# A change to a kernel

A Trainium2 kernel in raw Bass. Each change is traced through the code before it is run; then its result is given, and at the end why.

## The kernel

This version passes the check below. Parts that the changes do not touch are left out, as marked.

~~~python
import concourse.bass as bass
from concourse import mybir
from contextlib import ExitStack
P = 128
EPS = 1e-05
def macaron_kernel(nc, x, context, Wq, Wk, Wv, Wout, bout, gate_w, gate_b, expert_bias, w1, b1, w2, b2, out):
    fp32, f32r, i32, bf16, fp16 = (mybir.dt.float32, mybir.dt.float32r, mybir.dt.int32, mybir.dt.bfloat16,
                                   mybir.dt.float16)
    ALU = mybir.AluOpType
    ACT = mybir.ActivationFunctionType
    AX = mybir.AxisListType
    ds = bass.ds
    N = x.shape[0] * x.shape[1]
    D = x.shape[2]
    T = N // P
    KEYS = context.shape[0] * context.shape[1]
    KC = KEYS // P
    C = context.shape[2]
    H = Wq.shape[1] // D
# ... lines 20 to 26 left out
    G = 4
# ... lines 28 to 33 left out
    R = 12
# ... lines 35 to 44 left out
    slots = nc.dram_tensor("slots", [(E * REGION + EMPTY) * P, ROW], fp32, kind="Internal").ap()
    slot_tiles = slots.rearrange("(j p) w -> p j w", p=P)
    ctx = ExitStack()
    with ctx:
        def sb(name, shape, dt, where=ctx):
            return where.enter_context(nc.sbuf_tensor(name, shape, dt))
# ... lines 51 to 54 left out
        W1H = sb("w1_hi", [P, E, F], fp16)
        W1L = sb("w1_lo", [P, E, F], fp16)
        W2RAW = sb("w2_raw", [P, E, FC, D], fp32)
        W2HL = sb("w2_hi_lo", [P, E, FC, 2, D], fp16)
        XSN = sb("slot_xn", [P, 2, D], fp32)
        XTH = sb("slot_xT_hi", [P, 2, P], fp16)
        XTL = sb("slot_xT_lo", [P, 2, P], fp16)
        PICK = sb("row_picks", [P, E, P], bf16)
        BIAS = sb("bias_planes", [P, F + D], bf16)
        MH = sb("m_hi", [P, H, KEYS], fp16)
        ML = sb("m_lo", [P, H, KEYS], fp16)
        VWH = sb("vw_hi", [P, H, KC, D], fp16)
        VWL = sb("vw_lo", [P, H, KC, D], fp16)
        MRAW = sb("m_raw", [P, H, KEYS], fp32)
        VWRAW = sb("vw_raw", [P, H, KC * D], fp32)
# ... lines 70 to 72 left out
        BEFORE = sb("before", [P, P], bf16)
# ... lines 74 to 104 left out
        SEL = sb("sel", [P, SLOTS, E], fp32)
        ONF = sb("ones_f", [P, 1], fp32)
        NM = sb("neg_max", [P, 4], fp32)
        NMS = sb("neg_max_unscaled", [P, 4], fp32)
        BOUND = sb("bounds", [P, 3], fp32)
        BEXP = sb("bound_exponents", [P, 3], i32)
        BEXF = sb("bound_exponents_f", [P, 3], fp32)
        BSUM = sb("bound_quarters", [P, 2], fp32)
        SCI = sb("scale_bits", [P, 2], i32)
        UNI = sb("unscale_bits", [P, 2], i32)
        SQW = sb("squares_of_ww", [P, 2], bf16)
        SQ2 = sb("squares_of_w2", [P, 3], bf16)
        WMAX = sb("w1_then_w2_largest_column", [P, 2], fp32)
        WEXP = sb("w1_then_w2_exponents", [P, 2], i32)
        WSCE = sb("w1_then_w2_scale_exponents", [P, 2], i32)
        WSCI = sb("w1_then_w2_scale_bits", [P, 2], i32)
        HSC = sb("h_scale", [P, 1], fp32)
        TOTAL = sb("rows_of_experts", [P, E], fp32)
        YUNE = sb("y_unscale_exponent", [P, 1], i32)
        YUNI = sb("y_unscale_bits", [P, 1], i32)
        SU = sb("row_sum", [P, 4], fp32)
        RI = sb("row_inv", [P, 4], fp32)
        with ExitStack() as prep:
            WSQ = sb("w_squares", [P, 8, F], bf16, prep)
            BIAS32 = sb("b1_b2_rows", [P, F + D], fp32, prep)
            WSQ_REST = sb("room_1", [P, 384], fp32, prep)
            GM = sb("gate_w_mean", [E, 2], fp32, prep)
            GB = sb("gate_b", [P, E], fp32, prep)
            EB = sb("expert_bias", [P, E], fp32, prep)
            OHA = sb("onehot_first", [P, T, E], bf16, prep)
            SUMS = sb("onehot_sums", [P, 2, E], bf16, prep)
            LG0 = sb("logits_first", [P, HALF, E], fp32, prep)
            MX0 = sb("row_max_first", [P, HALF], fp32, prep)
            RANK = sb("rank", [P, HALF], fp32, prep)
            RNI = sb("rank_int", [P, 2, HALF], i32, prep)
            LOF = sb("rank_low", [P, T], fp16, prep)
            HIF = sb("rank_high_rows", [P, T], fp32, prep)
            SWT = sb("start_by_tile", [P, T, E], fp32, prep)
            SIDF = sb("first_slot_of_row", [P, T], fp32, prep)
            SIDX = sb("slot_of_row", [P, T], fp16, prep)
            IOT = sb("iota_h", [P, P], fp16, prep)
            VALF = sb("row_number", [P, T], fp32, prep)
            VAL = sb("row_code", [P, T], fp16, prep)
            OHLX = sb("onehot_low_rest", [P, CH, P], fp16, prep)
            ISF = sb("row_of_slot_f", [P, 3, SLOTS], fp32, prep)
            GWR = sb("gate_w", [E, D], fp32, prep)
            BN0 = sb("bn_first", [P, CH, 6], fp32, prep)
            CTX = sb("ctx", [P, KC, C], fp32, prep)
            CM = sb("ctx_mean", [C, 2], fp32, prep)
            CTXT = sb("ctxT", [C, KEYS], fp32, prep)
            CTXK = sb("ctxT_sharp", [C, KEYS], fp32, prep)
# ... lines 156 to 170 stand in the diff
        OHS = [XNB[:, :, :].rearrange("p s q -> p (s q)").bitcast(fp16)[:, c * CH * SLOTS:(c + 1) * CH * SLOTS]
               .rearrange("p (t j) -> p t j", t=CH) for c in range(NCH)]
        WQR, WKR, WVR, WOR = (HEADS[0:n, k, :].rearrange("p (h q) -> p h q", h=H) for k, n in enumerate((P, C, C, P)))
        MSC, VSC = (SCI[:, k:k + 1].bitcast(fp32) for k in range(2))
        MUN, VUN = (UNI[:, k:k + 1].bitcast(fp32) for k in range(2))
        SQUARES = [MH[0:C, 2 * k:2 * k + 2, :].rearrange("c h k -> c (h k)").bitcast(bf16)
                   .rearrange("c (h d) -> c h d", h=H) for k in range(2)]
        WW = ML[0:C, :, :].rearrange("c h k -> c (h k)").bitcast(fp32).rearrange("c (h s d) -> c h s d", h=H, s=2)
        CTXSQ = VWH[0:C, 0, :, :].rearrange("p c d -> p (c d)").bitcast(bf16)
        W2H, W2L = (W2HL[:, :, :, k, :] for k in range(2))
        W1S, W2S = (WSCI[:, k:k + 1].bitcast(fp32) for k in range(2))
        YUN = YUNI[:, :].bitcast(fp32)
        OHL = [XS[:, :, :].rearrange("p r w -> p (r w)").bitcast(fp16)[:, c * CH * P:(c + 1) * CH * P]
               .rearrange("p (t q) -> p t q", t=CH) for c in range(NCH - 1)] + [OHLX[:, :, :]]
        BK = [ctx.enter_context(nc.psum_tensor(f"bank{i}", [P, 512], fp32)) for i in range(8)]
        W2_PARTS = [range(0, 3), range(3, 6), range(6, E)]
        x_in = [sem(f"x_in{k}") for k in range(NCH)]
        gate_in, small_in, bout_in, ctx_in = sem("gate_w_in"), sem("small_in"), sem("bout_in"), sem("ctx_in")
        attw_in = [sem(f"attw_in{k}") for k in range(2)]
        w1_in, w2_in = [sem(f"w1_in{k}") for k in range(E // 2)], [sem(f"w2_in{k}") for k in range(len(W2_PARTS))]
        xs_out = sem("x_stats_out")
        memsets, consts_ready, fill_ready = sem("memsets"), sem("consts_ready"), sem("fill_ready")
        gate_scale_step, gate_ps, gate_ready = sem("gate_bias_and_weights_then_scales"), sem("gate_ps"), sem("gate_ready")
        w1_hi, w1_lo, w2_hi, w2_lo = sem("w1_hi"), sem("w1_lo"), sem("w2_hi"), sem("w2_lo")
        w_squares, w2_squares = sem("w1_b1_squares"), sem("w2_squares")
        w_sums_ps, w_scale_step, s_yhi = sem("w1_b1_w2_sums_ps"), sem("w_scale_step"), sem("y_hi_added")
        totals_kept = sem("totals_kept")
        bias_zero, bias_in, bias_step, bias_scaled = (sem("bias_zero"), sem("bias_in"), sem("bias_planes_step"),
                                                      sem("b1_then_b2_scaled"))
        w2_lo_pool = sem("w2_lo_by_pool")
        head_kept, head_hi = sem("m_then_vw_kept"), sem("m_then_vw_hi")
        ctxT_norms_ps, ctxT_squares, ctx_mean, ctxK_ready = (sem("ctxT_then_norms_ps"), sem("ctxT_then_squares"), sem("ctx_mean_ready"),
                                                    sem("ctxT_sharp_ready"))
        wT_ps, wT_ready, ww_ps, ww_ready = sem("wT_ps"), sem("wT_ready"), sem("ww_ps"), sem("ww_ready")
        m_ps, vw_ps = sem("m_ps"), sem("vw_ps")
        m_lo, vw_lo = sem("m_lo"), sem("vw_scaled_then_lo")
        neg_max_ready = sem("neg_max_unscaled_ready")
        pool_passed = sem("pool_passed")
        x_bn, x_agg, x_ve, x_rstd, x_shift = (sem("x_bn"), sem("x_mean_var"), sem("x_var_eps"), sem("x_rstd"),
                                              sem("x_shift"))
        x_T, xT_kept, x_logits = sem("x_T"), sem("xT_kept"), sem("x_logits")
        pick_step, picked, sums_ready = sem("pick_step"), sem("picked"), sem("sums_ready")
        rank0_ps, rank0_step, low_ready = sem("rank0_ps"), sem("rank0_step"), sem("onehot_low_ready")
        place_step, place_ready, place_ps, islot_ready = (sem("place_step"), sem("place_ready"), sem("place_ps"),
                                                          sem("row_of_slot_ready"))
        packed_ready = sem("packed_row_ready")
        ln_bn, ln_agg, ln_ve, ln_rstd, ln_shift, ln_xn, ln_T = (
            sem(n) for n in ("ln_bn", "ln_agg", "ln_ve", "ln_rstd", "ln_shift", "ln_xn", "ln_T"))
        xn_first = sem("xn_first_half")
        x2_bn, x2_agg, x2_ve, x2_rstd, x2_shift = (sem("x2_bn"), sem("x2_mean_var"), sem("x2_var_eps"),
                                                   sem("x2_rstd"), sem("x2_shift"))
        x2_T, x2T_kept, x2_logits = sem("x2_T"), sem("x2T_kept"), sem("x2_logits")
        onehot_step, onehot_ready, sum_ready = sem("onehot_step"), sem("onehot_ready"), sem("sum_ready")
        rank_ps, ranked, pos_step, pos_ready = sem("rank_ps"), sem("ranked"), sem("pos_step"), sem("pos_ready")
        sorted_rows = [sem(f"sorted_rows{k}") for k in range(2)]
        total_ps = sem("total_ps")
        table_step = [sem(f"table_step{r}") for r in range(2)]
        routed = sem("routed")
        tail_ready, tail_filled = sem("tail_ready"), sem("tail_filled")
        slot_in = [sem(f"slot_in{k}") for k in range(R)]
        x1_out = sem("x1_out")
        pool_moved = [sem(f"slot_gathered_then_scattered{k}") for k in range(R)]
        s_xn, s_xT, s_xhi, s_xlo, s_h, s_hhi, s_hlo, s_y, s_fin = (
            sem(n) for n in
            ("slot_xn_ready", "slot_xT_ps", "slot_xT_hi_ready", "slot_xT_lo_ready", "hT_ps", "hT_hi_ready",
             "hT_lo_ready", "y_ps", "slot_done"))
        x1_in = [sem("x1_first"), sem("x1_rest"), sem("x1_last")]
        xT_hi, xT_lo = sem("xT_hi_ready"), sem("xT_lo_ready")
        scores, neg_max, probs, row_inv, normed = (sem("scores"), sem("neg_max_ready"), sem("probs_ready"),
                                                   sem("row_inv_ready"), sem("probs_normed"))
        pT_ps, pT_hi, pT_lo, av = sem("probsT_ps"), sem("probsT_hi_ready"), sem("probsT_lo_ready"), sem("av_done")
        o_kept, oT_ps, x2_ready = sem("o_kept"), sem("oT_ps"), sem("x2_ready")
# ... lines 243 to 249 stand in the diff
        BEFORE_FFN = H - 2
        LOGITS, RANKS0, RANKS, TOTALS = 0, P, 0, 64
        TOTAL_BANK, PLACE_BANK, RANK_BANK = 1, 0, 7
        EARLY_GROUP = NG - 3
        EARLY = (EARLY_GROUP + 1) * G - (E - 1)
        LATE = SLOTS - EARLY
        BATCHES = [*range(0, EARLY, BATCH), *range(EARLY, SLOTS, BATCH)]
        W1_SUMS, W1_SQUARES = E + 1, E + 1
        W_SUMS_BANK, W1_PLACE, W2_PLACE = 1, slice(F // 2, F), slice(F // 4, F // 4 + 3)
        W1_SQUARES_AT = {0: [0, 1], 1: [2, 3], 2: [4, 5], 3: [6, 7]}
        WEIGHTS_SUMMED, WEIGHTS_SCALED, PICKS_MADE = 2, 7, 5
        CTX_SQUARED, CTX_NORMED, WW_SQUARED = 2, 3, 5
        CTX_SUMMED, WW_SUMMED = 2, 3
        GATE_STEPS, SCALED = 5, 12
        ROW_STEP, STAT_STEP, LOGIT_STEP, RANK_STEP = 1, 2, 4, 7
        SCALES_AT, NORMS = 8, 3 * P
        LEAST_EXP = 77
        M_QUARTERS, V_QUARTERS = 4 * 1 - 14 + 1, 1
        EMPTY_LINKS, EARLY_LINKS = 12, 13
        def router_bank(g, step=0):
            if g < NG - 1:
                return RANK_BANK
            return 5 + step if step <= STAT_STEP else (step - 1) % 2
        def rounds(slot, first=0):
            for n in range(first, UNITS + LAG_AV):
                slot(n)
        def score_bank(u):
            return BK[u % 2] if u < FIRST_UNITS else BK[(6, 0, 1)[(u - FIRST_UNITS) % 3]]
        def turn_bank(job):
            return 4 + job % 2 if job else 1
        def unit(u):
            return 0 <= u < UNITS
        def after(n, s, back):
            g = n // HG - back
            return [g] if n % HG == s and 0 <= g < NG else []
        def ahead(n, s):
            return after(n, s, -1)
        def tiles(step, lags, first=0):
            for m in range(first, SLOTS + lags):
                step(m)
        def wait_rows(eng, r, j):
            eng.wait_ge(s_fin, SLOTS * r + j + 1)
        def h_bank(j):
            return BK[2 + j % 4]
        def live(m, lag):
            return 0 <= m - lag < SLOTS
        def users(k):
            return (SLOTS - 1 - k) // R + 1
        registers = [0]
        def register_of(eng, at, top):
            registers[0] += 1
            reg = eng.alloc_register(f"loaded{registers[0]}")
            eng.reg_load(reg, at)
# ... lines 303 to 328 left out
        def split_at(m, lag):
            k, odd = divmod(m - lag - SPLIT_STEP, 2)
            return [divmod(k, 2)] if not odd and 0 <= k < 2 * H else []
# ... lines 332 to 336 left out
        def _(sp):
# ... lines 338 to 344 left out
            def load_heads(k):
                hs = slice(H // 2 * k, H // 2 * (k + 1))
                sp.dma_start(WQR[:, hs, :], Wq.rearrange("d (h q) -> d h q", h=H)[:, hs, :]).then_inc(attw_in[k], 16)
                sp.dma_start(WKR[:, hs, :], Wk.rearrange("c (h q) -> c h q", h=H)[:, hs, :]).then_inc(attw_in[k], 16)
                sp.dma_start(WVR[:, hs, :], Wv.rearrange("c (h q) -> c h q", h=H)[:, hs, :]).then_inc(attw_in[k], 16)
                sp.dma_start(WOR[:, hs, :], Wout.rearrange("(h p) q -> p h q", h=H)[:, hs, :]).then_inc(attw_in[k], 16)
# ... lines 351 to 412 left out
        def _(pool):
# ... lines 414 to 453 left out
            for c in range(NCH):
                own = slice(CH * c, CH * c + CH)
# ... lines 456 to 478 left out
            def vw_low(h):
# ... lines 480 to 484 left out
                apart(pool, pool_passed)
                pool.tensor_tensor(VWL[:, h, :, :].rearrange("p c d -> p (c d)"), VWRAW[:, h, :],
                                   VWH[:, h, :, :].rearrange("p c d -> p (c d)"), ALU.subtract)\
                    .then_inc(vw_lo, 1)
            def w2_low(e):
                done = 2 * e
                pool.wait_ge(w2_hi, e + 1)
                apart(pool, pool_passed)
                pool.tensor_scalar(W2RAW[:, e, :, :], W2RAW[:, e, :, :], W2S, 1.0, ALU.mult, ALU.mult)\
                    .then_inc(w2_lo_pool, 1)
                pool.wait_ge(w2_lo_pool, done + 1)
                apart(pool, pool_passed)
                pool.tensor_tensor(W2L[:, e, :, :], W2RAW[:, e, :, :], W2H[:, e, :, :], ALU.subtract)\
                    .then_inc(w2_lo_pool, 1)
            LEAD = 8
            for j in range(LEAD):
                gather(j)
            for j in range(SLOTS):
                gather(j + LEAD)
                if j in POOL_LOWS:
                    w2_low(j)
                for h, part in split_at(j + 5, 1):
                    if part == 1:
                        vw_low(h)
                if j == MOMENTS_AT - 4:
                    ln_power(0)
            def x2_power(g):
                own = slice(G * g, G * g + G)
                pool.wait_ge(x2_ve, g + 1)
                apart(pool, pool_passed)
                pool.tensor_tensor(ROWS[:, own, RSTD], ROWS[:, own, RSTD], NHALF[:, 0:G], ALU.pow)\
                    .then_inc(x2_rstd, 1)
            def sort_tile(g, i):
                if i == 0:
                    pool.wait_ge(pos_ready, g + 1)
                    pool.wait_ge(x2_shift, g + 1)
                    apart(pool, pool_passed)
                pool.indirect_dma_start(slots, bass.IndirectOffsetOnAxis(ap=POS[g % 2][:, i:i + 1], axis=0),
                                        ROWS[:, G * g + i, :], None).then_inc(sorted_rows[g % 2], 16)
            def slot(n):
                if n and unit(n - 1):
                    u = n - 1
                    pool.wait_ge(row_inv, u + 1)
                    apart(pool, pool_passed)
                    pool.tensor_scalar(PR[:, u % 4, :], PR[:, u % 4, :], RI[:, u % 4:u % 4 + 1], 2.0 ** P_BITS,
                                       ALU.mult, ALU.mult).then_inc(normed, 1)
                for g in ahead(n, 12):
                    ln_power(g)
                for i in range(G):
                    for g in after(n, 6 + 2 * i, 2):
                        sort_tile(g, i)
                for g in after(n, 28, 1):
                    x2_power(g)
            rounds(slot)
            for i in range(1, G):
                sort_tile(NG - 2, i)
            def step(m):
                if m == STAT_STEP:
                    x2_power(NG - 1)
                if RANK_STEP < m <= RANK_STEP + G // 2:
                    for i in range(2):
                        sort_tile(NG - 1, 2 * (m - RANK_STEP - 1) + i)
                if live(m, 6):
                    j = m - 6
                    wait_rows(pool, 1, j)
                    apart(pool, pool_passed)
                    pool.indirect_dma_start(
                        out_rows, bass.IndirectOffsetOnAxis(ap=XS[:, j % R, ID:ID + 1].bitcast(i32), axis=0),
                        XS[:, j % R, 0:D], None, bounds_check=N - 1, oob_is_err=False).then_inc(pool_moved[j % R], 16)
            tiles(step, 6)
        @block.scalar
        def _(act):
            act.dma_start(GWR[:, :], gate_w).then_inc(gate_in, 16)
            act.dma_start(GB[:, :], gate_b.partition_broadcast(P)).then_inc(small_in, 16)
            act.dma_start(EB[:, :], expert_bias.partition_broadcast(P)).then_inc(small_in, 16)
            act.dma_start(CTX[:, :, :], context.rearrange("b m c -> (b m) c").rearrange("(k p) c -> p k c", p=P))\
                .then_inc(ctx_in, 16)
            act.wait_ge(bias_zero, 1)
            for k in PLANES:
                act.dma_start(BIAS32[k:k + E, 0:F], b1).then_inc(bias_in, 16)
                act.dma_start(BIAS32[k:k + E, F:F + D], b2).then_inc(bias_in, 16)
            def xT_keep(q):
                act.wait_ge(x_T, q + 1)
                if q >= 2:
                    act.wait_ge(x_logits, q - 1)
                act.activation(XTC[q % 2], BK[XT_BANK[q % 2]][:, :], ACT.Copy).then_inc(xT_kept, 1)
            def wT_evac(h):
                act.wait_ge(wT_ps, h + 1)
                if h:
                    act.wait_ge(ww_ps, h)
                act.activation(WT[:, :], BK[WT_BANK][:, 0:P + 2 * C], ACT.Copy).then_inc(wT_ready, 1)
            def ww_evac(h):
                act.wait_ge(ww_ps, h + 1)
                act.activation(WW[:, h, :, :].rearrange("c s d -> c (s d)"), BK[WW_BANK][0:C, 0:2 * D], ACT.Copy)\
                    .then_inc(ww_ready, 1)
            def keep(h, part):
                act.wait_ge((m_ps, vw_ps)[part], h + 1)
                act.activation((MRAW, VWRAW)[part][:, h, :], BK[(M_BANK, VW_BANK)[part][h]][:, :], ACT.Copy)\
                    .then_inc(head_kept, 1)
            def head_high(h, part):
                act.wait_ge(head_kept, 2 * h + part + 1)
                if h == 0 and part == 0:
                    act.wait_ge(gate_scale_step, SCALED)
                if part == 0:
                    act.activation(MH[:, h, :], MRAW[:, h, :], ACT.Copy, scale=MSC).then_inc(head_hi, 1)
                else:
                    act.activation(VWH[:, h, :, :].rearrange("p c d -> p (c d)"), VWRAW[:, h, :], ACT.Copy, scale=VSC)\
                        .then_inc(head_hi, 1)
            def ww_square(part):
                act.wait_ge(ww_ready, H)
# ... lines 595 to 602 left out
            def w1_square(e):
                act.wait_ge(w1_in[e // 2], 16 * 2)
                square(e, slice(0, P), W1RAW[:, e, :])
            def b1_square():
                act.wait_ge(bias_in, 16 * 2 * len(PLANES))
                square(E, slice(0, E), BIAS32[0:E, 0:F])
# ... lines 609 to 614 left out
            def bias_high(k):
                own = slice(PLANES[k], P)
# ... lines 617 to 639 left out
            act.activation(MRAW[:, H - 1, :], BK[VW_BANK[0]][:, :], ACT.Square, accum_out=BOUND[:, 2:3])\
# ... lines 641 to 643 left out
            def head(h):
                keep(h, 0)
                keep(h, 1)
                if h + 1 < H:
                    ww_evac(h + 1)
                if h + 2 < H:
# ... lines 650 to 687 left out
                        j = m - 2
                        act.wait_ge(s_h, SLOTS * r + j + 1)
                        if j >= 3:
                            act.wait_ge(s_y, SLOTS * r + j - 2)
                        act.activation(HTH[:, j % 3, :], h_bank(j)[:, :], ACT.Relu).then_inc(s_hhi, 1)
                    if live(m, 0):
                        act.wait_ge(s_xT, SLOTS * r + m + 1)
                        if m >= 2:
                            act.wait_ge(s_h, SLOTS * r + m - 1)
                        act.activation(XTH[:, m % 2, :], BK[m % 2][:, 0:P], ACT.Copy, scale=2.0 ** SX_BITS)\
                            .then_inc(s_xhi, 1)
                    if live(m, -1):
                        slot_norm(m + 1)
                    if r == 0 and m == 0:
                        w2_high(1)
                    if r == 1 and m == STAT_STEP + 1:
                        x2T_evac(NG - 1)
                    if r == 0 and m < 2:
                        head(BEFORE_FFN + m)
                    if r == 0 and m in (2, 3):
                        ww_square(m - 2)
                    if r == 0 and m in W2_HIGHS:
                        for e in W2_HIGHS[m]:
                            w2_high(e)
                    if r == 0:
                        for h, part in split_at(m, 0):
                            head_high(h, part)
                    if r == 0 and m == NORM_AT:
                        ln_norm(0, range(G // 2, G))
                    if r == 0 and m == KEEP_AT:
                        ln_keep(0, turn_bank(0))
                    if r == 0 and m > SCORES_AT:
                        slot(m - SCORES_AT - 1)
                slot_norm(0)
                if r == 0:
                    w2_high(0)
                step(0)
                if r == 1:
                    o_evac(NG - 1)
                tiles(step, 5, 1)
            def slot(n):
                if unit(n):
                    act.wait_ge(neg_max, n + 1)
                    act.activation(NMS[:, n % 4:n % 4 + 1], NM[:, n % 4:n % 4 + 1], ACT.Copy, scale=MUN)\
                        .then_inc(neg_max_ready, 1)
                    act.wait_ge(neg_max_ready, n + 1)
                    if n >= 4:
                        act.wait_ge(pT_ps, n - 3)
                    act.activation(PR[:, n % 4, :], score_bank(n)[:, :], ACT.Exp, bias=NMS[:, n % 4:n % 4 + 1],
                                   scale=MUN, accum_out=SU[:, n % 4:n % 4 + 1]).then_inc(probs, 1)
# ... lines 738 to 746 stand in the diff
                    for g in ahead(n, 14 + i):
# ... lines 748 to 754 stand in the diff
            def o_evac(g):
                if g == 0:
                    act.wait_ge(bout_in, 16)
                act.wait_ge(av, HG * (g + 1))
                if g:
                    act.wait_ge(x2_logits, g)
                act.activation(XNT[:, :], BK[4 + g % 2][:, :], ACT.Identity, bias=BO[:, 0:1], scale=VUN)\
                    .then_inc(o_kept, 1)
            def x2T_evac(g):
                act.wait_ge(x2_T, g + 1)
                act.wait_ge(oT_ps, g + 1)
                act.activation(XNT[:, :], BK[router_bank(g, STAT_STEP)][:, :], ACT.Copy).then_inc(x2T_kept, 1)
            experts(0)
            rounds(slot, SLOTS + 4 - SCORES_AT)
            experts(1)
        @block.vector
        def _(dve):
            v = nc.vector
            def x_stats(c):
                dve.wait_ge(x_in[c], 16)
                if c:
                    dve.wait_ge(x_agg, c)
                for i in range(CH):
                    last = v.bn_stats(BN0[:, i, :], ROWS[:, CH * c + i, 0:D])
                last.then_inc(x_bn, 1)
            def x_moments(c):
                dve.wait_ge(x_bn, c + 1)
                for i in range(CH):
                    last = v.bn_aggr(ROWS[:, CH * c + i, SHIFT:SHIFT + 2], BN0[:, i, :])
                last.then_inc(x_agg, 1)
                dve.wait_ge(x_agg, c + 1)
                own = ROWS[:, CH * c:CH * c + CH, RSTD]
                v.tensor_scalar(own, own, EPS, None, ALU.add).then_inc(x_ve, 1)
            def shift_of(rows_):
                return v.scalar_tensor_tensor(out=ROWS[:, rows_, SHIFT], in0=ROWS[:, rows_, SHIFT], scalar=-1.0,
                                              in1=ROWS[:, rows_, RSTD], op0=ALU.mult, op1=ALU.mult)
            def x_shift_of(c):
                dve.wait_ge(x_rstd, c + 1)
                shift_of(slice(CH * c, CH * c + CH)).then_inc(x_shift, 1)
            def gate_weights():
                dve.wait_ge(gate_in, 16)
                v.tensor_reduce(GM[:, 0:1], GWR[:, :], AX.X, ALU.add).then_inc(gate_scale_step, 1)
                dve.wait_ge(gate_scale_step, 1)
                v.tensor_scalar(GM[:, 1:2], GM[:, 0:1], -1.0 / D, None, ALU.mult).then_inc(gate_scale_step, 1)
                dve.wait_ge(gate_scale_step, 2)
                v.tensor_scalar(GWR[:, :], GWR[:, :], GM[:, 1:2], 1.0, ALU.add, ALU.mult).then_inc(gate_scale_step, 1)
            def gate_biases():
                dve.wait_ge(small_in, 32)
                v.tensor_tensor(GBEB[:, :], GB[:, :], EB[:, :], ALU.add).then_inc(gate_scale_step, 1)
                dve.wait_ge(consts_ready, 4)
# ... lines 805 to 807 left out
            def pick_rows(hf):
                own = slice(HALF * hf, HALF * hf + HALF)
# ... lines 810 to 833 left out
            def split_ranks(hf):
                own = slice(HALF * hf, HALF * hf + HALF)
# ... lines 836 to 891 left out
            def slot_onehots(c):
                own = slice(CH * c, CH * c + CH)
# ... lines 894 to 921 left out
            def blocks(first, n, i, after_):
                step, count = table_step[1], table_count[1]
                own = slice(first, first + n)
# ... lines 925 to 995 left out
            def bias_rest(k):
                own = slice(PLANES[k], P)
# ... lines 998 to 1101 left out
            def experts(r):
                def step(m):
# ... lines 1104 to 1149 left out
                    if r == 0 and m == KEEP_AT:
                        xT_low(0, turn_bank(0), slice(0, G * P))
# ... lines 1152 to 1193 left out
            def x2_shift_of(g):
                dve.wait_ge(x2_rstd, g + 1)
                shift_of(slice(G * g, G * g + G)).then_inc(x2_shift, 1)
# ... lines 1197 to 1201 left out
                k = g % 2
                mine = OH[k]
                for i in steps:
                    if i == 0:
                        dve.wait_ge(x2_logits, g + 1)
                        dve.wait_ge(x2_rstd, g + 1)
                    elif i < 7:
                        dve.wait_ge(onehot_step, CHAIN * g + i)
                    if i == 0:
                        v.tensor_tensor(lg, BK[router_bank(g, LOGIT_STEP)][:, 0:G * E].rearrange("p (t e) -> p t e", e=E),
                                        over(ROWS[:, G * g:G * g + G, RSTD]), ALU.mult).then_inc(onehot_step, 1)
                    elif i == 1:
                        v.tensor_tensor(lg, lg, bias(GBEB), ALU.add).then_inc(onehot_step, 1)
                    elif i == 2:
                        v.tensor_reduce(MX[:, :], lg, AX.X, ALU.max).then_inc(onehot_step, 1)
                    elif i == 3:
                        v.tensor_tensor(lg, lg, over(MX[:, :]), ALU.is_ge).then_inc(onehot_step, 1)
                    elif i == 4:
                        v.tensor_tensor(lg, lg, bias(PREF), ALU.mult).then_inc(onehot_step, 1)
                    elif i == 5:
                        v.tensor_reduce(MX[:, :], lg, AX.X, ALU.max).then_inc(onehot_step, 1)
                    elif i == 6:
                        v.tensor_tensor(mine[:, :, 1:1 + G].rearrange("p e t -> p t e"), lg, over(MX[:, :]),
                                        ALU.is_equal).then_inc(onehot_ready, 1)
                    elif i == 7:
                        dve.wait_ge(onehot_ready, g + 1)
                        with nc.allow_low_precision(reason="whole numbers up to T are exact"):
                            v.tensor_reduce(OH[1 - k][:, :, 0], mine[:, :, :], AX.X, ALU.add)\
                                .then_inc(sum_ready, 1)
            def positions(g, steps):
                k = g % 2
                for i in steps:
                    if i == 0:
                        dve.wait_ge(rank_ps, g + 1)
                        counted = BK[router_bank(g, RANK_STEP)][:, RANKS:RANKS + E * G]                            .rearrange("p (e t) -> p e t", e=E)
                        v.tensor_tensor(WRK[:, :, :], counted, OH[k][:, :, 1:1 + G], ALU.mult).then_inc(ranked, 1)
                    elif i == 1:
                        dve.wait_ge(ranked, g + 1)
                        v.tensor_reduce(POSF[:, :], WRK[:, :, :].rearrange("p e t -> p t e"), AX.X, ALU.add)\
                            .then_inc(pos_step, 1)
                    else:
                        dve.wait_ge(pos_step, g + 1)
                        if g >= 2:
                            dve.wait_ge(sorted_rows[k], 16 * G * (g // 2))
                        v.tensor_copy(POS[k][:, :], POSF[:, :]).then_inc(pos_ready, 1)
            def slot(n):
                if unit(n):
                    dve.wait_ge(scores, n + 1)
                    v.tensor_reduce(NM[:, n % 4:n % 4 + 1], score_bank(n)[:, :], AX.X, ALU.max, negate=True)\
                        .then_inc(neg_max, 1)
# ... lines 1252 to 1258 stand in the diff
                    u = n - 1
                    dve.wait_ge(probs, u + 1)
                    v.reciprocal(RI[:, u % 4:u % 4 + 1], SU[:, u % 4:u % 4 + 1]).then_inc(row_inv, 1)
                for i in range(G):
                    for g in ahead(n, 7 + i):
                        if n == 7:
                            dve.wait_ge(x1_in[1], 16 * (NG - 2))
                        if g == NG - 1 and i == 0:
                            dve.wait_ge(x1_in[2], 16)
                        ln_stats(g, [i])
                for g in ahead(n, 11):
                    ln_moments(g)
                for g in ahead(n, 13):
                    ln_shift_of(g)
                for half in range(2):
                    for g in ahead(n, 21 + half):
                        xT_low(g, turn_bank(g), slice(half * 2 * P, (half + 1) * 2 * P))
                for i in range(G):
                    for g in after(n, 15 + i, 1):
                        new_row(g, i)
                    for g in after(n, 23 + i, 1):
                        x2_stats(g, i)
                for g in after(n, 27, 1):
                    x2_moments(g)
                for g in after(n, 30, 1):
                    x2_shift_of(g)
                for i in range(3):
                    for g in after(n, 29 + i, 1):
                        onehot(g, range(3 * i, min(3 * i + 3, 8)))
                    for g in after(n, 3 + i, 2):
                        positions(g, [i])
                for i in range(14):
                    for g in after(n, 6 + i, 2):
                        if g == EARLY_GROUP:
                            early_table(i)
            experts(0)
            rounds(slot, SLOTS + 5 - SCORES_AT)
            dve.wait_ge(routed, 2)
            experts(1)
        @block.tensor
        def _(pe):
            def x_transposes(q):
                pe.wait_ge(x_in[q // 2], 16)
                if q >= 2:
                    pe.wait_ge(xT_kept, q - 1)
                for i in range(G):
                    last = pe.transpose(BK[XT_BANK[q % 2]][:, i * P:(i + 1) * P], ROWS[:, G * q + i, 0:D], IDN[:, :])
                last.then_inc(x_T, 1)
            def keep_clock(bank=WW_BANK):
                pe.matmul(BK[bank][:, 2 * D:4 * D].rearrange("p (a q) -> p a q", a=2), ONES[:, :],
                          ONES[:, :].unsqueeze(1).to_broadcast([P, 2, P]), start=True, stop=True)
            def x_gate(q):
                pe.wait_ge(xT_kept, q + 1)
                out_ = BK[LOGIT_BANK[q // G]]
                for i in range(G):
                    at = LOGITS + (G * (q % G) + i) * E
                    last = pe.matmul(out_[:, at:at + E], XTC[q % 2][:, i * P:(i + 1) * P], GWT[:, :],
# ... lines 1316 to 1348 left out
            def three(out_, wh, wl, mh, ml, start, stop):
                pe.matmul(out_, wh, mh, start=start, stop=False)
                pe.matmul(out_, wh, ml, start=False, stop=False)
                return pe.matmul(out_, wl, mh, start=False, stop=stop)
# ... lines 1353 to 1357 left out
            def experts(r):
                loaded = {}
                def step(m):
# ... lines 1361 to 1368 left out
                    if r == 0 and m == 3:
                        pe.wait_ge(wT_ready, H)
                        pe.wait_ge(ww_ready, H)
                    if r == 0 and m == 4:
                        pe.wait_ge(head_kept, 2 * H)
# ... lines 1374 to 1377 left out
                    if live(m, 1) and m - 1 in BATCHES:
                        some = slice(m - 1, min([b for b in BATCHES if b > m - 1] + [SLOTS]))
                        loaded.update(zip(range(some.start, some.stop), experts_of(pe, some)))
                    if live(m, 4):
# ... lines 1382 to 1394 left out
                        for c in range(FC):
                            own = slice(c * P, (c + 1) * P)
# ... lines 1397 to 1407 left out
                    if live(m, 1):
# ... lines 1409 to 1418 left out
                        for c in range(FC):
                            own = slice(c * P, (c + 1) * P)
                            h_ = h_bank(j)[:, own].unsqueeze(1)
                            pe.matmul(h_, BIAS[:, own], PICK[:, ds(e1, 1), :], start=True, stop=False)
                            last = three(h_, W1H[:, ds(e1, 1), own], W1L[:, ds(e1, 1), own],
# ... lines 1424 to 1476 left out
            for q in range(2, 2 * NCH):
# ... lines 1478 to 1480 left out
                if q == 4:
                    pe.wait_ge(ctx_in, 16)
                    for c in range(KC):
                        last = pe.transpose(BK[M_BANK[0]][0:C, c * P:(c + 1) * P], CTX[:, c, :], IDN[:, :])
                    last.then_inc(ctxT_norms_ps, 1)
            def head_transposes(h):
                if h % (H // 2) == 0:
                    pe.wait_ge(attw_in[2 * h // H], 16 * 4)
# ... lines 1489 to 1500 left out
            def head_products(h):
# ... lines 1502 to 1507 left out
                for c in range(KC):
# ... lines 1509 to 1511 left out
            def head_rest(h):
                head_products(h)
                if h + 1 < H:
                    head_weights(h + 1)
                if h + 2 < H:
# ... lines 1517 to 1530 left out
                    .then_inc(w_sums_ps, 1)
            head_transposes(0)
            pe.wait_ge(ctxT_squares, CTX_SQUARED)
            pe.matmul(BK[VW_BANK[0]][:, :], ONES[0:C, :], CTXSQ, start=True, stop=True).then_inc(ctxT_norms_ps, 1)
            for _ in range(4):
                keep_clock(XT_BANK[0])
            head_weights(0)
            head_transposes(1)
            ranks0(0)
            for _ in range(6):
                keep_clock(XT_BANK[0])
            ranks0(1)
            totals0()
            pe.wait_ge(ctxK_ready, 1)
            for h in range(BEFORE_FFN):
                if h == 1:
                    pe.wait_ge(rank0_step, 6)
                head_rest(h)
                if h == 1:
                    slot_rows(0)
                if h == 2:
                    slot_rows(1)
                if h == 3:
                    slot_rows(2)
                    slot_rows(3)
                    w2_sum()
                    for k in range(W1_SUMS):
                        column_sums(k)
            def slot(n):
                if unit(n):
                    u = n
                    g, h, i = u // HG, (u // G) % H, u % G
                    if u == 0:
                        pe.wait_ge(s_xlo, SLOTS)
                        pe.wait_ge(m_lo, H)
                        pe.wait_ge(vw_lo, 2 * H)
                    if u % HG == 0:
                        pe.wait_ge(xT_lo, g + 1)
                    if u == FIRST_UNITS:
                        pe.wait_ge(s_fin, SLOTS)
                    if u >= 2:
                        pe.wait_ge(probs, u - 1 if u < FIRST_UNITS else u - 2)
                    cols = slice(i * P, (i + 1) * P)
                    three(score_bank(u)[:, :], AXH[:, g % 2, cols], AXL[:, g % 2, cols], MH[:, h, :], ML[:, h, :],
                          True, True).then_inc(scores, 1)
                if unit(n - LAG_AV):
                    u = n - LAG_AV
                    g, h, c = u // HG, (u // G) % H, u % G
                    hh = u // G
                    if c == 0:
# ... lines 1581 to 1588 stand in the diff
                    if u >= 2:
                        pe.wait_ge(pT_lo, u - 1)
                    for c in range(KC):
                        last = pe.transpose(BK[2 + u % 2][:, c * P:(c + 1) * P], PR[:, u % 4, c * P:(c + 1) * P],
                                            IDN[:, :])
                    last.then_inc(pT_ps, 1)
                for g in ahead(n, 19):
                    pe.wait_ge(xT_lo, g)
                    if g >= 2:
                        pe.wait_ge(o_kept, g - 1)
                    xn_transposes(g, turn_bank(g))
                for g in after(n, 14, 1):
                    o_transposes(g)
                for g in after(n, 20, 1):
                    x2_transposes(g)
                for g in after(n, 24, 1):
                    x2_gate(g)
                for g in after(n, 1, 2):
                    ranks(g)
                for g in after(n, 5, 2):
                    if g == EARLY_GROUP:
                        pe.wait_ge(sum_ready, g + 1)
                        pe.matmul(BK[RANK_BANK][:, TOTALS:TOTALS + E], ONES[:, :], OH[1 - g % 2][:, :, 0],
                                  start=True, stop=True).then_inc(total_ps, 1)
            def o_transposes(g):
                pe.wait_ge(o_kept, g + 1)
                if g:
                    pe.wait_ge(ranked, g)
                if g == NG - 2:
                    pe.wait_ge(table_step[1], 1)
                for i in range(G):
                    last = pe.transpose(BK[router_bank(g, ROW_STEP)][:, i * D:(i + 1) * D],
                                        XNT[:, i * P:(i + 1) * P], IDN[:, :])
                last.then_inc(oT_ps, 1)
            def x2_transposes(g):
                pe.wait_ge(x2_ready, G * g + G)
                for i in range(G):
                    last = pe.transpose(BK[router_bank(g, STAT_STEP)][:, i * P:(i + 1) * P], ROWS[:, G * g + i, 0:D],
                                        IDN[:, :])
                last.then_inc(x2_T, 1)
            def x2_gate(g):
                pe.wait_ge(x2T_kept, g + 1)
                for i in range(G):
                    last = pe.matmul(BK[router_bank(g, LOGIT_STEP)][:, i * E:(i + 1) * E],
                                     XNT[:, i * P:(i + 1) * P], GWT[:, :],
                                     start=True, stop=True)
                last.then_inc(x2_logits, 1)
            def ranks(g):
                pe.wait_ge(onehot_ready, g + 1)
                if g:
# ... lines 1639 to 1653 left out
            for n in range(SLOTS + 4 - SCORES_AT, UNITS + LAG_AV - G):
# ... lines 1655 to 1657 left out
            for n in range(UNITS + LAG_AV - G, UNITS + LAG_AV):
# ... lines 1659 to 1678 left out
~~~

## The check

Each version is built for the chip and then run in the instruction-level simulator with its race detector on. The run must end, and the outputs must be finite and agree with the reference within bounds. A version can fail by a data race, a semaphore race, a deadlock, NaN or inf, wrong values, a read of memory that it has not written, or a refusal by the build. The simulator fills memory that was never written with NaN and refuses most reads of bytes that still belong to an earlier tile. The race detector takes semaphore waits and drains, with what follows from them, as order. Queue order serves between TensorE's matmuls and transposes, except in the row-tile case below; on another engine it does not order a compute instruction's write after an earlier compute instruction's read, whatever the distance. It also counts as data races, when nothing orders them, two engines on one PSUM bank and 32-partition quadrant, reads included; two matmuls from different row tiles of one tiling mode into one bank and quadrant; and two Pool instructions in which different Q7 cores both read or both write the same 16 partitions, the cores being counted from each operand's start partition. A wait on an engine's compute instruction covers its earlier compute instructions. Most reads of SBUF or PSUM bytes last written under another tensor's name are refused, padding included.

## Change 1, to the kernel above

~~~diff
--- before.py
+++ after.py
@@ -156,15 +156,15 @@
             WT = sb("wqT_wkT_wvT", [P, P + 2 * C], fp32, prep)
             HEADS = sb("wq_wk_wv_wout", [P, 4, H * D], fp32, prep)
         with ExitStack() as ffn:
-            ATT_PLACE = sb("room_2", [P, 7168], fp32, ffn)
+            ATT_PLACE = sb("room_2", [P, 9216], fp32, ffn)
             HTH = sb("hT_hi", [P, 3, FC * P], fp16, ffn)
             HTL = sb("hT_lo", [P, 3, FC * P], fp16, ffn)
         with ExitStack() as att:
             AXH = sb("xT_hi", [P, 2, G * P], fp16, att)
             AXL = sb("xT_lo", [P, 2, G * P], fp16, att)
             PR = sb("probs", [P, 4, KEYS], fp32, att)
-            PTH = sb("probsT_hi", [P, 2, KC, G * P], fp16, att)
-            PTL = sb("probsT_lo", [P, 2, KC, G * P], fp16, att)
+            PTH = sb("probsT_hi", [P, 3, KC, G * P], fp16, att)
+            PTL = sb("probsT_lo", [P, 3, KC, G * P], fp16, att)
         XN = XNB[:, 0, :].rearrange("p (g d) -> p g d", g=G)
         XNT = XNB[:, 1, :]
         XTC = [XNB[:, k, :] for k in range(2)]
@@ -243,7 +243,7 @@
         block = ctx.enter_context(nc.Block())
         HG = H * G
         UNITS = NG * HG
-        LAG_T, LAG_AV = 3, 8
+        LAG_T, LAG_AV = 3, 9
         XT_BANK, LOGIT_BANK, WT_BANK, WW_BANK = [0, 1], [2, 3], 4, 5
         M_BANK = [6, 3, 6, 3, 6, 3, 6, 6]
         VW_BANK = [7, 2, 7, 2, 7, 2, 7, 7]
@@ -738,9 +738,9 @@
                 if unit(n - LAG_T):
                     u = n - LAG_T
                     act.wait_ge(pT_ps, u + 1)
-                    if u % G == 0 and u // G >= 2:
-                        act.wait_ge(av, G * (u // G) - G)
-                    act.activation(PTH[:, (u // G) % 2, :, (u % G) * P:(u % G + 1) * P],
+                    if u % G == 0 and u // G >= 3:
+                        act.wait_ge(av, G * (u // G) - 2 * G)
+                    act.activation(PTH[:, (u // G) % 3, :, (u % G) * P:(u % G + 1) * P],
                                    BK[2 + u % 2][:, :].rearrange("p (c q) -> p c q", c=KC), ACT.Copy)\
                         .then_inc(pT_hi, 1)
                 for i in range(G):
@@ -748,7 +748,7 @@
                         ln_norm(g, [i])
                 for g in ahead(n, 20):
                     ln_keep(g, turn_bank(g))
-                for g in after(n, 8, 1):
+                for g in after(n, 9, 1):
                     o_evac(g)
                 for g in after(n, 22, 1):
                     x2T_evac(g)
@@ -1252,7 +1252,7 @@
                 if unit(n - LAG_T - 1):
                     u = n - LAG_T - 1
                     dve.wait_ge(pT_hi, u + 1)
-                    at = (slice(None), (u // G) % 2, slice(None), slice((u % G) * P, (u % G + 1) * P))
+                    at = (slice(None), (u // G) % 3, slice(None), slice((u % G) * P, (u % G + 1) * P))
                     v.tensor_tensor(PTL[at], BK[2 + u % 2][:, :].rearrange("p (c q) -> p c q", c=KC),
                                     PTH[at], ALU.subtract).then_inc(pT_lo, 1)
                 if unit(n - 1):
@@ -1581,8 +1581,8 @@
                         pe.wait_ge(pT_lo, G * hh + G)
                         if h == 0 and g >= 2:
                             pe.wait_ge(o_kept, g - 1)
-                    three(BK[4 + g % 2][:, :], VWH[:, h, c, :], VWL[:, h, c, :], PTH[:, hh % 2, c, :],
-                          PTL[:, hh % 2, c, :], h == 0 and c == 0, h == H - 1 and c == KC - 1).then_inc(av, 1)
+                    three(BK[4 + g % 2][:, :], VWH[:, h, c, :], VWL[:, h, c, :], PTH[:, hh % 3, c, :],
+                          PTL[:, hh % 3, c, :], h == 0 and c == 0, h == H - 1 and c == KC - 1).then_inc(av, 1)
                 if unit(n - LAG_T):
                     u = n - LAG_T
                     pe.wait_ge(normed, u + 1)
~~~

### Trace

1. The diff, hunk by hunk.
   - `ATT_PLACE` ("room_2") grows from 7168 to 9216 fp32, which moves `HTH` and `HTL`. `PTH` and `PTL` grow from 2 to 3 buffers.
   - `LAG_AV` goes from 8 to 9, which changes every loop bound written with it (`rounds`, and the PE loops ending at `UNITS + LAG_AV`).
   - ACT: the `av` wait before a `PTH` write becomes `G*(u//G) - 2*G` from the fourth head (`u // G >= 3`) on, and the index becomes `% 3`.
   - ACT: `o_evac` moves from `after(n, 8, 1)` to `after(n, 9, 1)`.
   - DVE: the `PTL`/`PTH` index becomes `% 3`.
   - PE: the operands of `three(BK[4 + g % 2]...)` become `hh % 3`.

2. Sizes. A [P, 512] bank holds the scores, so KEYS = 512 and KC = 4. G = 4, and eight entries in `M_BANK` give H = 8. E = 8 and D = 128. Four calls of `slot_rows` indicate NCH = 4, and `for q in range(2, 2 * NCH)` with four tiles each gives T = 32 and NG = 8. So HG = 32 and UNITS = 256; the residues below need only HG = 32, whatever NG is.

3. Does the reserved room still cover the attention tensors? `AXH` and `AXL` take 2048 bytes each, `PR` 8192, and `PTH` and `PTL` now 3·4·512·2 = 12288 each. The sum is 36864 bytes, and 9216·4 = 36864. `HTH` starts where `PTL` ends, so attention and FFN tensors do not overlap.

4. Does the moved `HTH` meet live preparation data? `HTH` covers about 36864–39936. Summing the prep tensors puts `HEADS` near 25700–42100 (C = 96), so `HTH` now covers mostly the Wout part.
   - Wout is presumably read by `head_weights`, whose body is left out; its result is evacuated by `ww_evac`.
   - ACT runs `head(6)` at m = 0 of `experts(0)`. That calls `ww_evac(7)`, which does `act.wait_ge(ww_ps, h + 1)`, i.e. 8.
   - The first `HTH` write is at m = 2 on the same engine, after that wait. `HTL` follows `s_hhi`. This closes on the `ww_ps` wait.

5. Do `PTH` and `PTL`, now 12288–36864, meet prep data? Their writers follow `pT_ps`. PE raises that only after `m_lo`, `vw_lo` and every head product. The routing readers are behind the slot work already waited for with `s_xlo`. No open reader is visible.

6. Is there space? Only the furthest end of the three stacked scopes counts: before, prep near 42.1 KB; now, FFN at 36864 + 6144 = 43008. Growth is about 0.9 KB. Several tensors in the omitted lines carry no size, so the total cannot be formed.

7. The three-buffer ring. Head hh reuses the buffer of hh − 3. For u = 12, hh = 3, ACT waits `av` ≥ 12 − 8 = 4, which is all four products of head 0. For hh = 10 it waits 32, products of heads 0–7. For the last, hh = 63, it waits 244, heads 0–60. `PTL` is written after `pT_hi`, so it inherits that wait. PE waits `pT_lo` ≥ 4·hh + 4 before reading. The index is `% 3` in all three places. The ring closes.

8. Can the longer lag deadlock? Head hh's last `PTL` is written at n = 4·hh + 3 + 4 = 4·hh + 7; its first product comes at n = 4·hh + 9. The reuse wait for hh needs head hh − 3, whose last product is issued at 4·hh − 12 + 3 + 9 = 4·hh, while the copy is at 4·hh + 3. No cycle appears.

9. Accumulator banks 4 and 5. The last product of group g is issued at n = 32(g+1) + 8. `o_evac(g)` runs at 32(g+1) + 9 and waits `av` 32(g+1). `xn_transposes(g)` at residue 19 waits `o_kept` ≥ g − 1, so the bank it enters has been evacuated. This closes.

10. What does one more round do to other residues? `rounds` runs `range(first, UNITS + LAG_AV)`. The last n was 263, residue 7; it is now 264, residue 8.
    - ACT: `o_evac(7)` would need n = 265, so it remains with the explicit `o_evac(NG - 1)` in `experts(1)`, once.
    - DVE: `positions` uses residues 3–5. At n = 264 `early_table` would have g = 6, not `EARLY_GROUP` = 5. Nothing is added.
    - PE: the printed residues of `slot` (19, 14, 20, 24, 1, 5) do not include 8. The tail loop bodies are left out.
    - Pool: `for g in after(n, 6 + 2 * i, 2): sort_tile(g, i)` has residue 8 for i = 1. At n = 264, `after` gives g = 264//32 − 2 = 6 = NG − 2, which is valid. So `sort_tile(6, 1)` now runs inside `rounds(slot)`.

11. Is that tile also scattered elsewhere? Directly after `rounds(slot)` Pool runs `for i in range(1, G): sort_tile(NG - 2, i)`. Before the change the loop reached residue 6 (n = 262, i = 0) and this tail supplied i = 1, 2, 3. Now i = 1 is issued twice. Both instructions read `POS[0][:, 1:2]` and `ROWS[:, 25, :]`, and both write the same rows of `slots` in DRAM.

12. Does anything order the two scatters? `sort_tile` waits on `pos_ready` and `x2_shift` only when i == 0. For i = 1 there is no wait at all, and nothing on `sorted_rows[0]` stands between the two. At n = 264 the `unit(n - 1)` branch of Pool is false (263 ≥ 256), so no Pool wait separates them either. The Trainium skill's DMA page states that two DMAs, even on one engine and queue, are not ordered in their writes; only a wait on the first one's completion semaphore orders them. The equal data does not make them ordered. This is a write against a write on the same DRAM bytes.

13. What of the semaphore? `sorted_rows[0]` serves groups 0, 2, 4, 6: 4·4·16 = 256 before, 272 now. The largest printed wait is `positions` for g = 6, at 192, satisfied before the duplicate. Any final wait on 256 stands in omitted lines; it could be met with one scatter still missing. That is a second, later fault and depends on unseen lines.

14. Weighing. The buffers, ring and bank use hold. The extra Pool round duplicates `sort_tile(NG - 2, 1)` on every schedule, and the two unordered scatters meet at issue, before any final wait on the count. The forecast is a data race in the DRAM tensor `slots`; a semaphore race on `sorted_rows[0]` is the next candidate.

Verdict before the run: it fails with a data race (chance of passing: 5 in 100).

### Result

The version failed with a data race.

~~~text
RaceCondition: Single-core race (core 0)
WRITE(slots) without proper synchronization with prior op WRITE(slots) that updates sorted_rows0 to 224, but this WRITE only waited on sorted_rows0 >= 192. Both are SDMA packets (numbered per (queue, engine) ring, over the whole run, in the order their producers registered them): prior is packet #64 on SWDGE queue 0 (qPoolDynamic) engine 0; current is packet #65 on SWDGE queue 0 (qPoolDynamic) engine 0: same ring (engine 0), but no packet from #64 up to (not including) #65 carries DMB or WB, and a bit on the later packet itself orders nothing before it. Remedy: DMB or WB on the earlier packet  [cut]
Prior Instruction I-1958 :  PL DMACopy out=[dt.float32@slots_set:[[131, 34688], [1, 131]]] in=[dt.float32@rows_set+3275:[[4192, 128], [1, 131]], dt.int32@pos0_set+1:[[4, 128], [1, 1]], R[Pool_last_index_1956]] queue=qPoolDynamic mode=Copy oob_is_err=True cce_op=AluOpType.bypass single_packet=False ant_dge_precooked=False  update:S[sorted_rows0]+=16
Current Instruction I-1961 :  PL DMACopy out=[dt.float32@slots_set:[[131, 34688], [1, 131]]] in=[dt.float32@rows_set+3275:[[4192, 128], [1, 131]], dt.int32@pos0_set+1:[[4, 128], [1, 1]], R[Pool_last_index_1959]] queue=qPoolDynamic mode=Copy oob_is_err=True cce_op=AluOpType.bypass single_packet=False ant_dge_precooked=False  update:S[sorted_rows0]+=16
~~~

## Trying a fix

Steps 10 to 12 found this fault. I-1958 and I-1961 are the two issues of `sort_tile(NG - 2, 1)`: the first completes `sorted_rows0` at 224, while the second has waited only for 192. The tail after `rounds(slot)` must start at tile 2.

~~~diff
--- before.py
+++ after.py
@@ -537,5 +537,5 @@
                     x2_power(g)
             rounds(slot)
-            for i in range(1, G):
+            for i in range(2, G):
                 sort_tile(NG - 2, i)
             def step(m):
~~~

Round 264 issues tile 1 of group 6 and the tail now adds tiles 2 and 3, so each tile is scattered once and `sorted_rows[0]` ends at 256 again. Tile 0 still takes the waits in round 262. No other printed residue gains an action in round 264. The left-out PE tail loops and the space total remain unseen, but the build and most of the run already passed them. Chance of passing: 88 in 100.

The patched version passed the check.

The pass confirms that the duplicate scatter was the only fault the check met. The patched version was not run on a chip. The patch cures it and gives up no overlap and no part of the change, but the literal 2 holds only for a lag of 9 or 10. Moving Pool's residues from `6 + 2 * i` to `7 + 2 * i` is another place for the cure (not run). The try's "the build and most of the run already passed them" holds for the space total, which the build settled; the message does not show that PE had passed its left-out tail loops.

## Why change 1 failed

The Trainium skill's DMA page gives the rule: one ring does not order two DMAs' writes; the completion semaphore does. Before the change the loop ended on residue 7, which matches no tile, so the tail issued this one alone.

On a chip the two copies carry the same bytes to the same rows. The surplus 16 could release a later full-count wait early, but that wait is in left-out lines (not run).

The trace in hindsight. The forecast was right, and steps 10 to 12 decided it.

Recounted: 36864 bytes of attention tensors, 43008 with the FFN tensors, n = 264 with residue 8, and 256 against 272 on `sorted_rows[0]` all agree.

Step 4 rested partly on left-out readers of `HEADS`, step 5 on left-out readers of the preparation tensors, step 6 on unseen sizes, and step 13's final wait on an unseen line. Since the patched version keeps the larger buffers and the lag of 9 and passes, the check found nothing in the space, ring and bank doubts. The surplus count of step 13 is absent there: the total returns to 256.

To carry over. When a pipeline lag also sets a loop's trip count, run the added rounds through every engine's residue tests and compare them with the hand-written tail after the loop, since a tile can then be issued by both.
